# A change to a kernel

A Trainium2 kernel in raw Bass. Each change is traced through the code before it is run; then its result is given, and at the end why.

## The inputs

The reference program's inputs, by name, type and shape:

~~~text
x: float32 [64, 64, 128]
ctx_1024: float32 [64, 64, 128]
mask_Bx1x1xS2_bf1: bool [64, 1, 1, 64]
g_xattn: float32 [2]
g_ffn: float32 [2]
L0_xattn_Wq: float32 [128, 128]
L0_xattn_bq: float32 [128]
L0_xattn_Wqa: float32 [128, 16]
L0_xattn_bqa: float32 [16]
L0_xattn_Wk: float32 [128, 128]
L0_xattn_bk: float32 [128]
L0_xattn_Wka: float32 [128, 16]
L0_xattn_bka: float32 [16]
L0_xattn_Wv: float32 [128, 128]
L0_xattn_bv: float32 [128]
L0_xattn_Wt: float32 [128, 128]
L0_xattn_bt: float32 [128]
L0_xattn_Wp: float32 [128, 128]
L0_xattn_bp: float32 [128]
L0_ffn_W_router: float32 [128, 8]
L0_ffn_b_router: float32 [8]
L0_ffn_W1: float32 [8, 128, 512]
L0_ffn_b1: float32 [8, 512]
L0_ffn_W2: float32 [8, 512, 128]
L0_ffn_b2: float32 [8, 128]
L1_xattn_Wq: float32 [128, 128]
L1_xattn_Wk: float32 [128, 128]
L1_xattn_Wv: float32 [128, 128]
L1_xattn_Wo: float32 [128, 128]
L1_ffn_router_w: float32 [8, 128]
L1_ffn_w1: float32 [8, 128, 512]
L1_ffn_w2: float32 [8, 512, 128]
~~~

## The kernel

This version passes the check below. Parts that the changes do not touch are left out, as marked.

~~~python
from contextlib import ExitStack
import concourse.bass as bass
from concourse import mybir
ALU = mybir.AluOpType
ACT = mybir.ActivationFunctionType
F32 = mybir.dt.float32
F16 = mybir.dt.float16
U32 = mybir.dt.uint32
I32 = mybir.dt.int32
U8 = mybir.dt.uint8
AX = mybir.AxisListType.X
ds = bass.ds
P = 128
D = 128
SEQ = 64
NB = 64
NTOK = NB * SEQ
NT = NTOK // P
CT_TILES = 4
CHUNK = CT_TILES * P
NC = NTOK // CHUNK
NP = NC // 2
CB = CHUNK // SEQ
H, DH = 16, 8
HP = H // 2
HG = 4
E, FF, TOPK = 8, 512, 2
# ... lines 28 to 32 left out
TILES = (SLOTS // TILE + E, SLOTS // TILE)
# ... lines 34 to 43 left out
QK_SCALE = (float(DH) ** -0.5, 1.0)
MASKED = -60000.0
STORED = 32
# ... lines 47 to 49 left out
XS_LEAD = 8
# ... lines 51 to 54 left out
def build(nc, A, out):
    ctx = ExitStack()
    with ctx:
        def sb(name, shape, dt=F32):
            return ctx.enter_context(nc.sbuf_tensor(name, shape, dt))
        def sem(name):
            return ctx.enter_context(nc.semaphore(name))
# ... lines 62 to 65 left out
        mask_dram = nc.dram_tensor("mask_row", [NT, P], F16).ap()
        X = sb("X", [P, NT, D + E])
        XN = sb("XN", [P, NT, D])
        W = sb("W", [P, 11, D])
        wq, wqT, wk, wkT, wv, wtT, wp, wq1T, wk1T, wv1T, wo1T = (W[:, i, :] for i in range(11))
# ... lines 71 to 81 left out
        ident = sb("ident", [P, P])
# ... lines 83 to 99 left out
        rstd = sb("rstd", [P, NT])
        std = sb("std", [P, NT])
        lpart = sb("lpart", [P, CT_TILES, E])
        nwt = sb("nwt", [P, 2, 2 * CT_TILES])
# ... lines 104 to 118 left out
        zrow = sb("zrow", [P, ROW16], F16)
# ... lines 120 to 125 left out
        big1 = sb("big1", [P, 80, E])
# ... lines 127 to 140 left out
        mask16 = sb("mask16", [NT, P], F16)
# ... lines 142 to 147 left out
        def at(kb, shape, dt=F32):
            size = {F32: 4, U32: 4, F16: 2}[dt]
            n = 1
            for s in shape:
                n *= s
            a = int(kb * 256)
            assert a + n * size // 4 <= WORK // 4, (kb, shape)
            v = work[:, a:a + n * size // 4]
            if dt is not F32:
                v = v.bitcast(dt)
            names = "abcdef"[:len(shape)]
            if len(shape) > 1:
                v = v.rearrange(f"p ({' '.join(names)}) -> p {' '.join(names)}",
                                **{k: s for k, s in zip(names[1:], shape[1:])})
            return v
# ... lines 163 to 182 left out
        kb16 = at(84, [H])
# ... lines 184 to 186 left out
        smx = at(84.75, [H])
        ssum = at(84.85, [16])
        srec = at(84.95, [16])
# ... lines 190 to 196 stand in the diff
        yrow = at(18.5, [XS_LEAD, 2, D])
        yc = at(44, [4, CT_TILES, TOPK, D])
        fixs = at(104, [7, ROW16], F16)
        qmask = at(0, [2, HG, HG, CHUNK], F16)
        kmask = at(77.5, [2, HG, HG, CHUNK], F16)
# ... lines 202 to 211 stand in the diff
        v9 = at(68, [2, CT_TILES, H, 2, DH + 1])
        xnT1 = at(40, [2, CHUNK])
        q16 = [w[:, 2 * s * CHUNK:2 * (s + 1) * CHUNK].rearrange("p (h n) -> p h n", h=2)
               for w, s in ((w1l, 0), (w1l, 1), (w1h, 0), (w1h, 1), (w1h, 2), (w1h, 3), (w1l, 2), (w1l, 3))]
        k16 = at(28, [NC, 2, CHUNK], F16)
        pack_more = at(4, [2, CT_TILES, TOPK, ROW16], F16)
        w1raw1 = w2[:, 3 * HG * CHUNK // 2:3 * HG * CHUNK // 2 + 2 * FF].rearrange("p (u n) -> p u n", u=2)
        pexp = XN[:, NT // 2:NT, :].rearrange("p (u t) d -> p u (t d)", u=2)
        PS = ctx.enter_context(nc.psum_tensor("PS", [P, 8, 512], F32))
        PF = PS[:, :, :].rearrange("p b n -> p (b n)")
        def banks(b, n):
            return PF[:, b * 512:b * 512 + n]
        w_late = sem("w_late")
# ... lines 225 to 237 left out
        att_ps, x1_done = sem("att_ps"), sem("x1_done")
# ... lines 239 to 245 left out
        tails = sem("tails")
        zero, filled = sem("zero"), sem("filled")
# ... lines 248 to 253 left out
        ff = {k: [sem(f"f_{k}{u}") for u in range(n)] for k, n in
              (("xin", XS_LEAD), ("xT", 2), ("xT_sb", 2), ("up", 2), ("hid", 2), ("y", 2), ("yrow", 2), ("turn", 1),
               ("stored", XS_LEAD), ("biased", 1))}
        rounds = [TILES[l] // XS_LEAD for l in range(2)]
        before = [0, rounds[0]]
        y_sum = sem("y_sum")
        x_ff = [sem(f"x_ff{l}") for l in range(2)]
        xn3, x3t_ps, x3t_sb = sem("xn3"), sem("x3t_ps"), sem("x3t_sb")
        qk_ps, qk_hi, qk_lo = sem("qk_ps"), sem("qk_hi"), sem("qk_lo")
        qk_out = [sem(f"qk_out{u}") for u in range(2)]
        mask_rows, mask_T, mask_sb, mask_out = (sem(f"mask_{k}") for k in ("rows", "T", "sb", "out"))
        blank, xnT1_read = sem("blank"), sem("xnT1_read")
# ... lines 266 to 272 stand in the diff
        s_ps, s_max = sem("s_ps"), sem("s_max")
        n_ready, nT_ps, nT_sb = sem("n_ready"), sem("nT_ps"), sem("nT_sb")
# ... lines 275 to 277 left out
        stored = sem("stored")
        YC = (6, 4)
# ... lines 280 to 305 left out
        def pair(p):
            return slice(2 * p * CT_TILES, (2 * p + 2) * CT_TILES)
# ... lines 308 to 323 left out
        def slots(l, c):
            return tiles(c if l == 0 else c % 4)
# ... lines 326 to 342 left out
        q_out, Q_STORED = x_in, 3 * 16 + PART_STORES
        QK_LOADS = 3 + HG
# ... lines 345 to 351 stand in the diff
                .rearrange("p b (s n) -> p b s n", s=2)
        def by_bank(x):
# ... lines 354 to 357 left out
        GROUPS = (NP, NP + 1)
        ROUTE = {"norm": (12, 20, 28, 33, 36), "choose": (13, 21, 28, 34, 37), "normed": (14, 22, 29, 34, 37),
# ... lines 360 to 364 left out
        def max_stored(engine):
            for term in range(2):
                diag = nmax_dram[term].rearrange("j b n -> (j b) n")[0:HG * HG:HG + 1, :]
                engine.dma_start(diag.rearrange("j (m n) -> m j n", n=P), nmaxT[64 * term:64 * term + 64, :]).then_inc(n_out, 16)
# ... lines 369 to 372 left out
        WEIGHTED_PS, TURNED_PS, HEADS_PS = PS[:, 4, 0:HG * SEQ], PS[:, 4, 2 * P:3 * P], PS[:, 5, 0:H * (DH + 1)]
        @block.gpsimd
        def _(pool):
# ... lines 376 to 410 left out
            g.memset(zrow[:], 0.0).then_inc(zero, 1)
# ... lines 412 to 417 left out
            for e in range(2):
                g.dma_start(w1raw[:, e, :], A["w1_0"][e]).then_inc(w1_in[0][e], 16)
# ... lines 420 to 434 left out
            def experts(l):
                def step(i, q):
                    pool.wait_ge(ff["yrow"][q % 2], (i + before[l]) * (XS_LEAD // 2) + q // 2 + 1)
                    g.tensor_tensor(turn[:, q:q + 1], lane[0:1, :], lane[0:1, :], ALU.mult).then_inc(ff["turn"][0], 1)
                    for u in range(2):
                        g.indirect_dma_start(
                            ys[l], bass.IndirectOffsetOnAxis(xin[:, q, u, :].bitcast(U32)[:, D:D + 1], 0),
                            yrow[:, q, u, :], None).then_inc(ff["stored"][q], 16)
                expert_tiles(pool, l, step)
            pool.wait_ge(fold_in, 4)
            g.tensor_copy(X[:, :, D:DE], bc(crow_lg, 1, NT))
            for e in range(E):
# ... lines 447 to 451 left out
                g.dma_start(w1raw[:, e % 2, :], A["w1_0"][e]).then_inc(w1_in[0][e % 2], 16)
# ... lines 453 to 483 left out
        def load_rows(sp, l, i_tile, q):
            for u in range(2):
                r = sp.value_load(rows_i[0:1, ds(i_tile * 2 + u, 1)], min_val=0, max_val=XS_ROWS - P)
                sp.dma_start(xin[:, q, u, :].bitcast(U32), xs[l][ds(r, P), :]).then_inc(ff["xin"][q], 16)
# ... lines 488 to 493 left out
        def _(sp):
# ... lines 495 to 498 left out
            for c in range(NC):
                sp.dma_start(X[:, tiles(c), 0:D], x_rows[:, tiles(c), :]).then_inc(x_in[c], 16)
                sp.dma_start(ctx_tok[:, tiles(c), :], c_rows[:, tiles(c), :]).then_inc(x_in[c], 16)
                if c == 1:
                    sp.dma_start(W[:], A["W"].rearrange("w i o -> i w o")).then_inc(w_in, 16)
                    sp.dma_start(wa[:], A["wa"].rearrange("w i o -> i w o")).then_inc(w_in, 16)
                    sp.dma_start(wr[:], A["wr"].rearrange("w i o -> i w o")).then_inc(w_in, 16)
                    sp.dma_start(brb[:], A["br"].partition_broadcast(P)).then_inc(w_in, 16)
                    sp.dma_start(bcol[:], A["bcol"]).then_inc(w_in, 16)
                    sp.dma_start(bacol[:], A["bacol"]).then_inc(w_in, 16)
# ... lines 509 to 515 stand in the diff
            sp.wait_ge(zero, 1)
            sp.dma_start(nmax_dram.rearrange("t j b n -> (t j b n)").rearrange("(p m n) -> p m n", p=P, m=2),
                         bc(zrow[:, 0:D * 2], 1, 2)).then_inc(filled, 16)
            def keys_stored(c):
                sp.wait_ge(qk_lo, c + 1)
# ... lines 521 to 531 stand in the diff
                sp.wait_ge(*scattered(0, u))
            def experts(l):
                def step(i, q):
                    wait(sp, ff["stored"][q], (i + before[l]) * STORED)
                    load_rows(sp, l, i * XS_LEAD + q, q)
                for q in range(0 if l == 0 else HEAD, XS_LEAD):
                    step(0, q)
                with sp.Fori(1, rounds[l]) as i:
                    for q in range(XS_LEAD):
                        step(i, q)
                if l == 0:
                    for c in range(NC // 2, NC):
                        keys_stored(c)
                for q in range(XS_LEAD):
                    sp.wait_ge(ff["stored"][q], STORED * (before[l] + rounds[l]))
            def y_load(l, c):
                rows, s_, _ = y_slot(l, c)
                if c >= YC[l]:
# ... lines 550 to 556 stand in the diff
            sp.dma_start(q3[96:97, :, :, :].rearrange("p u r n -> p (u r n)").rearrange("p (m n) -> p m n", n=P),
# ... lines 558 to 565 stand in the diff
            def load_keys(c):
                u = c % 2
                sp.wait_ge(k_blank, u + 1)
                if c >= 2:
                    sp.wait_ge(s_ps, CT_TILES * (c - 1))
                if c >= 3:
                    sp.wait_ge(st_ps, CT_TILES * (c - 2))
                sp.dma_start(k3[0:QK_ROWS, c % 3, :, :], qk_dram[1][c]).then_inc(qk_in[u], 16)
                blocks(kmask, 1, c, qk_in[u])
                row = mask_dram[tiles(c), :].rearrange("s p -> (s p)").unsqueeze(0).unsqueeze(1)
                sp.dma_start(kmask[96:97, u, :, :, :].rearrange("o j r n -> o (j r) n"),
                             row.broadcast_to([1, H, CHUNK])).then_inc(qk_in[u], 16)
            def load_queries(c):
# ... lines 579 to 585 stand in the diff
            def load_max(c):
                sp.wait_ge(nT_sb, c + 1)
                sp.wait_ge(n_in, 16 * c)
                max_stored(sp)
                if c >= 2:
                    sp.wait_ge(st_ps, CT_TILES * (c - 1))
                sp.wait_ge(n_out, 32 * (c + 1))
                max_loaded(sp, c)
            def w1_load(e):
# ... lines 595 to 622 stand in the diff
                         A["w2_1"].rearrange("e (c p) d -> p e c d", p=P)).then_inc(w2_in, 16)
            sp.wait_ge(table, 2)
# ... lines 625 to 629 left out
            experts(1)
            for c in range(NC):
                y_load(1, c)
            sp.wait_ge(stored, 16 * NC)
        @block.tensor
        def _(pe):
            t = nc.tensor
            def mm(o, lhsT, rhs, start=True, stop=True):
                return t.matmul(o, lhsT, rhs, start=start, stop=stop, skip_group_check=True)
# ... lines 639 to 646 left out
            mm(PS[:, 5, D:D + 1], wa32[:, 0, :, :].rearrange("p j h -> p (j h)"), bcol[:, 0:1]).then_inc(fold_ps, 1)
            def q_logits(c):
# ... lines 649 to 651 left out
                mm(PS[j:j + 32, 6 + c // 4, :], wqqa, xnT[:, cols(c)]).then_inc(soft["logits"], 1)
# ... lines 653 to 676 left out
            def weights_transposed(r, a):
                pe.wait_ge(soft["weights"], 2 * r + a + 1)
                if (r, a) == (1, 1):
                    pe.wait_ge(x1_done, 3)
# ... lines 681 to 685 left out
            def pool_(r, a):
# ... lines 687 to 689 left out
                if (r, a) == (1, 1):
                    pe.wait_ge(x1_done, 4)
# ... lines 692 to 697 left out
                mm(PS[:, 4 + a, :], w, xp[:, a * 512:(a + 1) * 512]).then_inc(soft["projected"], 1)
# ... lines 699 to 744 left out
            def key_parts(c):
                pe.wait_ge(u_done, NC)
                if c >= 2:
                    pe.wait_ge(qk_lo, c - 1)
                mm(PS[:, BANK_K[c % 2], :], wk1T, ctT[:, cols(c)]).then_inc(qk_ps, 1)
# ... lines 750 to 773 left out
            def experts(l):
# ... lines 775 to 832 left out
                down(n - 1, XS_LEAD - 1, expert(TILES[l] - 1))
            experts(0)
            pe.wait_ge(mask_rows, 1)
            t.transpose(PS[:, 4, 0:NT], mask_f[:], ident[0:NT, 0:NT]).then_inc(mask_T, 1)
            def query_transposed(c):
# ... lines 838 to 863 stand in the diff
                    pe.wait_ge(qk_in[c % 2], 16 * QK_LOADS * (c // 2 + 1))
                if T >= 1:
                    pe.wait_ge(s_max, T)
                for b in range(2):
                    q_ = slice(s * P + b * SEQ, s * P + (b + 1) * SEQ)
                    for r in range(HG):
                        ins = mm(PF[b * SEQ:(b + 1) * SEQ, r * 256:(r + 1) * 256], q3[0:97, c % 2, r, q_],
                                 kmask[0:97, c % 2, :, r, q_])
                ins.then_inc(s_ps, 1)
            def scores_by_key(T):
                c, s = T // CT_TILES, T % CT_TILES
                if s == 0:
                    pe.wait_ge(qm_in[c % 2], 16 * HG * (c // 2 + 1))
# ... lines 877 to 885 left out
            def weigh(T):
                c, s = T // CT_TILES, T % CT_TILES
                pe.wait_ge(p_done, T + 1)
                if s == 0:
                    pe.wait_ge(v9_sb, c + 1)
# ... lines 891 to 911 left out
            def heads_transposed(T):
# ... lines 913 to 916 left out
                t.transpose(TURNED_PS, onorm, ident[:]).then_inc(oT_ps, 1)
            def project_heads(T):
                pe.wait_ge(oT_sb, T + 1)
                if T >= 1:
                    pe.wait_ge(x3_done, T)
                mm(PS[:, 6, 0:DE], oT[:, T % 2, :], wox[:]).then_inc(o_ps, 1)
# ... lines 923 to 936 stand in the diff
                    heads_by_query(g - 2)
                if 0 <= g - 3 < NT:
                    heads_transposed(g - 3)
                if 0 <= g - 4 < NT:
                    project_heads(g - 4)
# ... lines 942 to 952 stand in the diff
                    for s in range(CT_TILES):
                        T = k * CT_TILES + s
                        ins = mm(PS[:, 7, s * D:(s + 1) * D], ctT[:, T * P:(T + 1) * P], wv1T)
                    ins.then_inc(v9_ps, 1)
                for k in route_at("rank", g):
                    pe.wait_ge(v9_sb, min(2 * k + 5, NC))
                    route_rank(1, k)
            route_total(1)
            experts(1)
        @block.scalar
        def _(act):
# ... lines 964 to 966 left out
            def load(c):
                act.wait_ge(xt_ps, c + 1)
                a.activation(xnT[:, cols(c)], PS[:, XT_BANK[c], :], ACT.Copy).then_inc(xt_done, 1)
                act.wait_ge(c_ps, c + 1)
                a.activation(ctT[:, cols(c)], PS[:, CT_BANK[c], :], ACT.Copy).then_inc(c_done, 1)
            def fold_copied():
                act.wait_ge(fold_ps, 2)
                a.activation(foldT.rearrange("p i d -> p (i d)"), PS[:, 4, :], ACT.Copy).then_inc(gates, 1)
            def route_high(l, c):
# ... lines 976 to 978 left out
                a.activation(pack_of(l, c)[:, :, 0, 0:D], XN[:, slots(l, c), :], ACT.Copy).then_inc(pack_hi, 1)
            def route_copy(l, c):
                act.wait_ge(pack_lo, l * NC + c + 1)
                a.activation(pack_of(l, c)[:, :, 1, 0:2 * D], pack_of(l, c)[:, :, 0, 0:2 * D], ACT.Copy).then_inc(rt[l]["packed"], 1)
            def route_exp(l, p):
                act.wait_ge(gap, l * NP + p + 1)
                a.activation(wexp[:, group(l, p)], wdif[:, group(l, p)], ACT.Exp).then_inc(gap_exp, 1)
            for step, m, n in ORDER:
# ... lines 987 to 989 left out
                elif step == "exp":
                    act.wait_ge(soft["shifted"], 2 * m + n + 1)
                    a.activation(se[:, half], sl[:, half], ACT.Exp, scale=float(DH) ** -0.5).then_inc(soft["exp"], 1)
                elif step == "pooled":
                    act.wait_ge(soft["pooled"], 2 * m + n + 1)
                    a.activation(xp[:, half], PS[:, 2 + n, :], ACT.Copy).then_inc(soft["pooled_sb"], 1)
                elif step == "keys":
                    act.wait_ge(gsem["ps"], m + 1)
                    act.wait_ge(consts, 2)
                    a.activation(g32[:, m * NB // 2:(m + 1) * NB // 2, 0:H], PS[:, 2 + m, :].rearrange("p (b h) -> p b h", h=H),
                                 ACT.Copy).then_inc(gsem["sb"], 1)
                elif step == "fold" and m == 0:
                    fold_copied()
                elif step == "keyparts":
                    for c in (2 * m, 2 * m + 1):
                        act.wait_ge(qk_ps, c + 1)
                        act.wait_ge(soft["head_prod"], 4)
                        a.activation(k16[:, c, 0, :], PS[:, BANK_K[c % 2], :], ACT.Copy).then_inc(qk_hi, 1)
# ... lines 1008 to 1014 left out
            def experts(l):
                f, i0 = ff, before[l]
                act.wait_ge(table, l + 1)
                act.wait_ge(w_late, 16 * NL)
                def step(i, q):
                    v, m = q % 2, (i + i0) * (XS_LEAD // 2) + q // 2
                    act.wait_ge(f["up"][v], m + 1)
                    wait(act, f["y"][v], m)
                    b = 2 + 2 * v
                    if l == 0:
                        e = act.value_load(eidx_i[0:1, l, ds(i * XS_LEAD + q, 1)], min_val=0, max_val=E - 1)
                        for c in range(FC):
                            ins = a.activation(hid[:, v, c, :], PF[:, b * 512 + c * TILE:b * 512 + (c + 1) * TILE],
                                               ACT.Relu, bias=b1[:, ds(e * FC + c, 1)], scale=1 / WSCALE)
                    else:
                        ins = a.activation(hid[:, v, :, :].rearrange("p c n -> p (c n)"), banks(b, 1024),
                                           ACT.Gelu, scale=1 / WSCALE)
                    ins.then_inc(f["hid"][v], 1)
                expert_tiles(act, l, step)
            experts(0)
            act.wait_ge(mask_T, 1)
            a.activation(mask_bias[:], PS[:, 4, 0:NT], ACT.Copy).then_inc(mask_sb, 1)
            act.wait_ge(ff["stored"][XS_LEAD - 1], STORED * rounds[0])
            def blanked(m, s_):
                a.activation(m.rearrange("p j r n -> p (j r n)").rearrange("p (m n) -> p m n", n=2 * D),
# ... lines 1040 to 1057 stand in the diff
                if 0 <= T < NT:
                    act.wait_ge(st_ps, T + 1)
# ... lines 1060 to 1068 stand in the diff
                T = g - 3
                if 0 <= T < NT:
# ... lines 1071 to 1073 left out
                    a.activation(oT[:, T % 2, :], TURNED_PS, ACT.Copy).then_inc(oT_sb, 1)
                k = chunk_at(g, 3 - LEAD)
                if k is not None:
                    act.wait_ge(nT_ps, k + 1)
                    if k >= 1:
                        act.wait_ge(n_out, 32 * k)
                    a.activation(nmaxT, PS[:, 7, 0:P // 2].bitcast(F16), ACT.Copy).then_inc(nT_sb, 1)
                    if k == 0:
# ... lines 1082 to 1087 stand in the diff
                    act.wait_ge(blank, 1)
                    if k >= 2:
                        act.wait_ge(av_ps, CT_TILES * (k - 1))
                    for hb in range(2):
                        ph = slice(hb * 64, hb * 64 + 64)
                        ins = a.activation(v9[ph, k % 2, :, :, hb, 0:DH].rearrange("p s h d -> p (s h) d"),
                                           PS[ph, 7, :].rearrange("p (n d) -> p n d", d=DH), ACT.Copy)
                    ins.then_inc(v9_sb, 1)
                    if k == 0:
                        act.wait_ge(q_blank, 1)
# ... lines 1098 to 1106 left out
            for c in range(NC):
                act.wait_ge(x_ff[1], c + 1)
                act.dma_start(out_rows[:, tiles(c), :], X[:, tiles(c), 0:D]).then_inc(stored, 16)
        @block.vector
        def _(dve):
            n = [0]
            v_ = nc.vector
            def link(ins):
                n[0] += 1
                ins.then_inc(dve_step, 1)
# ... lines 1117 to 1127 stand in the diff
                x, y, z = nwt[:, 0, 0:w], rstd[:, t], nwt[:, 1, 0:w]
                link(v_.tensor_scalar(x, mv[:, t, 1], EPS, None, ALU.add))
                link(v_.tensor_scalar(y.bitcast(I32), x.bitcast(I32), -0.5, float(0x5F3759DF), ALU.mult, ALU.add))
                link(v_.scalar_tensor_tensor(out=z, in0=y, scalar=-0.5 * RS_SCALE, in1=y, op0=ALU.mult, op1=ALU.mult))
                link(tt(z, z, x, ALU.mult))
                link(v_.scalar_tensor_tensor(out=y, in0=z, scalar=1.5 * RS_SCALE, in1=y, op0=ALU.add, op1=ALU.mult))
                link(tt(z, y, y, ALU.mult))
# ... lines 1135 to 1140 stand in the diff
                    ins = v_.tensor_scalar(XN[:, slot + s, :], X[:, T, 0:D], mv[:, T, 0:1], rstd[:, T:T + 1],
                                           ALU.subtract, ALU.mult)
                    if s % CT_TILES == CT_TILES - 1:
# ... lines 1144 to 1150 stand in the diff
                o = slice(e * FF, (e + 1) * FF)
                link(v_.tensor_scalar(w1h[:, o], raw[:, e % 2, :], WSCALE, None, ALU.mult))
                v_.scalar_tensor_tensor(out=w1l[:, o], in0=raw[:, e % 2, :], scalar=WSCALE, in1=w1h[:, o],
                                        op0=ALU.mult, op1=ALU.subtract).then_inc(w1_lo[l], 1)
            def load(c):
# ... lines 1156 to 1160 left out
                if c == 0:
                    dve.wait_ge(w_in, 16 * NW)
                    dve.wait_ge(consts, 1)
                    v_.tensor_copy(wa32[:, :, :, 0:H], bc(wa[:], 2, 4)).then_inc(fold_in, 1)
# ... lines 1165 to 1185 left out
            def shift(r, a):
# ... lines 1187 to 1198 left out
                tt(g3, g3, bc(mx, 2, SEQ), ALU.subtract).then_inc(soft["shifted"], 1)
            def weights(r, a):
# ... lines 1201 to 1205 left out
                tt(e3, e3, bc(srec[:, g_], 2, SEQ), ALU.mult).then_inc(soft["weights"], 1)
# ... lines 1207 to 1215 left out
            def heads(r, a):
# ... lines 1217 to 1224 left out
                if r == 0:
                    tt(gp[:, b_, :], bc(wa[:, 1, :], 1, NB // 2), bc(pq[:, b_], 2, H), ALU.mult).then_inc(gsem["moving"], 1)
# ... lines 1227 to 1273 left out
            def route_rows(l, p):
                t = group(l, p)
                a_, b2 = rtmp[:, 0, 0:width(t), :], rtmp[:, 1:3, 0:width(t), :]
# ... lines 1277 to 1347 left out
            for step, m, a in ORDER:
# ... lines 1349 to 1368 left out
                elif step == "keyparts":
                    for c in (2 * m, 2 * m + 1):
                        dve.wait_ge(qk_hi, c + 1)
                        tt(k16[:, c, 1, :], PS[:, BANK_K[c % 2], :], k16[:, c, 0, :], ALU.subtract)\
                            .then_inc(qk_lo, 1)
# ... lines 1374 to 1377 left out
                elif step == "rows":
# ... lines 1379 to 1382 left out
                elif step == "scale":
                    scaled_values(m)
                elif step == "add":
# ... lines 1386 to 1392 stand in the diff
                f, i0 = ff, before[l]
                def parts(i, q):
                    v, m = q % 2, (i + i0) * (XS_LEAD // 2) + q // 2
                    dve.wait_ge(f["xT"][v], m + 1)
                    wait(dve, f["up"][v], m)
                    v_.tensor_copy(xgT[:, v, :, :].rearrange("p h n -> p (h n)"), PS[:, v, 0:TILE].bitcast(F16))\
                        .then_inc(f["xT_sb"][v], 1)
                def result(i, q):
                    v, m = q % 2, (i + i0) * (XS_LEAD // 2) + q // 2
                    dve.wait_ge(f["y"][v], m + 1)
                    if not (isinstance(i, int) and i + i0 == 0):
                        dve.wait_ge(f["turn"][0], (i + i0 - 1) * XS_LEAD + q + 1)
                        dve.wait_ge(f["stored"][q], (i + i0) * STORED)
                    y = PS[:, 6 + v, 0:2 * D].rearrange("p (u d) -> p u d", u=2)
                    if l == 0:
                        e = dve.value_load(eidx_i[0:1, l, ds(i * XS_LEAD + q, 1)], min_val=0, max_val=E - 1)
                        tt(yrow[:, q, :, :], y, bc(b2b[:, ds(e * D, D)], 1, 2), ALU.add).then_inc(f["biased"][0], 1)
                        dve.wait_ge(f["biased"][0], i * XS_LEAD + q + 1)
                        y = yrow[:, q, :, :]
                    for u in range(2):
                        w = xin[:, q, u, :].bitcast(F32)[:, D + 1:D + 2]
                        ins = v_.tensor_scalar(yrow[:, q, u, :], y[:, u, :], w, None, ALU.mult)
                    ins.then_inc(f["yrow"][v], 1)
                def round_(i, first, last):
                    for q in range(XS_LEAD):
                        if q < XS_LEAD - 1:
                            parts(i, q + 1)
                        elif not last:
                            parts(i + 1, 0)
                        if q >= 1:
                            result(i, q - 1)
                        elif not first:
                            result(i - 1, XS_LEAD - 1)
                rounds_ = TILES[l] // XS_LEAD
                parts(0, 0)
                round_(0, True, False)
                with dve.Fori(1, rounds_ - 1) as i:
                    round_(i, False, False)
                round_(rounds_ - 1, False, True)
                result(rounds_ - 1, XS_LEAD - 1)
            def combine(l, c):
                rows, s_, value = y_slot(l, c)
                x = X[:, tiles(c), 0:D]
                if l == 0:
                    dve.wait_ge(y_sum, c + 1)
                else:
                    dve.wait_ge(s_, value)
# ... lines 1440 to 1449 stand in the diff
            link(v_.tensor_scalar(mask_f[:], mask_f[:], -1.0, None, ALU.add))
            v_.tensor_scalar(mask_f[:], mask_f[:], BIG, None, ALU.mult).then_inc(mask_rows, 1)
            v_.tensor_scalar(wox[:], wox[:], gt[:, 1:2], None, ALU.mult)
            link(v_.memset(cum16[:], 0.0))
            link(v_.memset(v9, 0.0))
# ... lines 1455 to 1473 stand in the diff
                if 0 <= T < NT:
                    dve.wait_ge(o_ps, T + 1)
                    tt(X[:, T, :], X[:, T, :], PS[:, 6, 0:DE], ALU.add).then_inc(x3_done, 1)
                T = g - 3
                if 0 <= T < NT:
# ... lines 1479 to 1481 left out
                    if T >= 1:
                        dve.wait_ge(oT_ps, T)
# ... lines 1484 to 1502 stand in the diff
                    route_lg(1, k)
                for k in route_at("choose", g):
# ... lines 1505 to 1508 left out
                    route_rows(1, k)
                    route_weights(1, k)
# ... lines 1511 to 1518 stand in the diff
            route_table(1)
            experts(1)
            for c in range(NC):
                combine(1, c)
_OUT = ((NB, SEQ, D), "float32")
def kernel(**inputs):
# ... lines 1525 to 1553 left out
    A, feed = {}, {}
    for name, a in arrays.items():
        a = np.ascontiguousarray(a)
        feed[f"in_{name}"] = a
        A[name] = nc.dram_tensor(f"in_{name}", a.shape, mybir.dt.from_np(a.dtype), kind="ExternalInput").ap()
# ... lines 1559 to 1562 left out
~~~

## The check

Each version is built for the chip and then run in the instruction-level simulator with its race detector on. The run must end, and the outputs must be finite and agree with the reference within bounds. A version can fail by a data race, a semaphore race, a deadlock, NaN or inf, wrong values, a read of memory that it has not written, or a refusal by the build. The simulator fills memory that was never written with NaN and refuses most reads of bytes that still belong to an earlier tile. The race detector takes semaphore waits and drains, with what follows from them, as order. Queue order serves between TensorE's matmuls and transposes, except in the row-tile case below; on another engine it does not order a compute instruction's write after an earlier compute instruction's read, whatever the distance. It also counts as data races, when nothing orders them, two engines on one PSUM bank and 32-partition quadrant, reads included; two matmuls from different row tiles of one tiling mode into one bank and quadrant; and two Pool instructions in which different Q7 cores both read or both write the same 16 partitions, the cores being counted from each operand's start partition. A wait on an engine's compute instruction covers its earlier compute instructions. Most reads of SBUF or PSUM bytes last written under another tensor's name are refused, padding included.

## Change 1, to the kernel above

~~~diff
--- before.py
+++ after.py
@@ -190,7 +190,7 @@
         uT = at(85.5, [2, CHUNK])
         w1raw = at(90, [2, FF])
         padt = at(94, [E, 2, ROW16], F16)
-        b2b = at(104, [E * D])
+        b2b = at(44, [E * D])
         xin = at(0, [XS_LEAD, 2, ROW16], F16)
         xgT = at(8.25, [2, 2, TILE], F16)
         hid = at(10.25, [2, FC, TILE])
@@ -202,10 +202,11 @@
         oTs = at(44, [2, 4 * SEQ])
         q3 = at(32, [2, HG, CHUNK], F16)
         k3 = w2[:, 0:3 * HG * CHUNK // 2].bitcast(F16).rearrange("p (u r n) -> p u r n", u=3, r=HG)
-        rmaxq = at(48, [2, CT_TILES, H])
-        nmax = at(48.5, [CT_TILES * H])
-        nmax16 = at(48.75, [2, CT_TILES * H], F16)
-        nmaxT = at(49, [P], F16)
+        maxf = big1[:].rearrange("p a e -> p (a e)")
+        rmaxq = maxf[:, 0:128].rearrange("p (u s h) -> p u s h", u=2, s=CT_TILES)
+        nmax = maxf[:, 128:192]
+        nmax16 = maxf[:, 192:256].bitcast(F16).rearrange("p (u n) -> p u n", u=2)
+        nmaxT = maxf[:, 256:320].bitcast(F16)
         orec = at(49.25, [H])
         onorm = at(49.5, [H * DH])
         oT = at(50.5, [2, P])
@@ -266,7 +267,7 @@
         ones_in = sem("ones_in")
         qk_in = [sem(f"qk_in{u}") for u in range(2)]
         qm_in = [sem(f"qm_in{u}") for u in range(2)]
-        q_blank, k_blank = sem("q_blank"), sem("k_blank")
+        q_blank, q_blank1, k_blank = sem("q_blank"), sem("q_blank1"), sem("k_blank")
         n_out = sem("n_out")
         n_in = sem("n_in")
         v9_ps, v9_sb = sem("v9_ps"), sem("v9_sb")
@@ -345,7 +346,8 @@
         LEAD = 6
         G0, G1 = -LEAD - 2, NT + 10
         BANK_RANK = (6, 7)
-        BANK_Q, BANK_K, BANK_X3, BANK_LG = (2, 5), (4, 5), (3, 4), 6
+        BANK_K, BANK_LG = (4, 5), 6
+        BANK_X3, BANK_Q = (3, 4, 3, 4, 3, 4, 5, 7), (2, 5, 2, 5, 5, 7, 5, 7)
         RANK0, TOTAL0 = 320, 384
         def attended_ps(c):
             return banks(2 * (c % 2), 1024).rearrange("p (b n) -> p b n", b=2)[:, :, 0:2 * DEE]\
@@ -509,7 +511,6 @@
                     sp.dma_start(bpb[:], A["bp"].partition_broadcast(P)).then_inc(w_in, 16)
                     sp.dma_start(g4[:], A["g"].partition_broadcast(P)).then_inc(w_in, 16)
             sp.dma_start(b1[:], A["b1"]).then_inc(w_late, 16)
-            sp.dma_start(b2b, A["b2"].partition_broadcast(P)).then_inc(w_late, 16)
             sp.dma_start(mask_u8[:], A["mask"]).then_inc(w_late, 16)
             sp.dma_start(w2[:].rearrange("p (e c d) -> p e c d", e=E, c=FC),
                          A["w2_0"].rearrange("e (c p) d -> p e c d", p=P)).then_inc(w_late, 16)
@@ -521,11 +522,15 @@
                 parts_store(1, c, k16[:, c, :, :], qk_out[c % 2])
             for c in range(NC // 2):
                 keys_stored(c)
+            sp.wait_ge(x1_done, NC)
+            sp.dma_start(b2b, A["b2"].partition_broadcast(P)).then_inc(w_late, 16)
             sp.wait_ge(table, 1)
             sp.wait_ge(consts, 3)
             for e in range(E):
                 r = sp.value_load(tail_i[0:1, e:e + 1], min_val=0, max_val=XS_ROWS - TILE)
                 sp.dma_start(xs[0][ds(r, TILE), :].rearrange("(u p) n -> p u n", p=P), padt[:, e, :, :].bitcast(U32)).then_inc(tails, 16)
+            sp.wait_ge(mask_rows, 1)
+            sp.dma_start(mask_dram, mask16[:]).then_inc(mask_out, 16)
             sp.wait_ge(tails, 16 * E)
             sp.wait_ge(spare, 16)
             for u in range(4):
@@ -550,7 +555,7 @@
                     sp.wait_ge(x_ff[l], c - YC[l] + 1)
                 sp.dma_start(rows.rearrange("p s k d -> p s (k d)"), y_rows(l, c)).then_inc(s_, 16)
             experts(0)
-            for c in range(NC):
+            for c in range(YC[0]):
                 y_load(0, c)
             for u in range(2):
                 sp.wait_ge(qk_out[u], PART_STORES * (NC // 2))
@@ -558,8 +563,6 @@
                          bc(ones16[0:1, :], 1, 2 * HG * CHUNK // P)).then_inc(ones_in, 16)
             sp.dma_start(k3[96:104, :, :, :].rearrange("p u r n -> p (u r n)").rearrange("p (m n) -> p m n", n=P),
                          bc(ones16[0:8, :], 1, 3 * HG * CHUNK // P)).then_inc(ones_in, 16)
-            sp.wait_ge(mask_rows, 1)
-            sp.dma_start(mask_dram, mask16[:]).then_inc(mask_out, 16)
             def blocks(dst, which, c, s_):
                 for j in range(HG):
                     sp.dma_start(dst[j:QK_ROWS:HG, c % 2, j, :, :], qk_dram[which][c, j:QK_ROWS:HG]).then_inc(s_, 16)
@@ -579,7 +582,7 @@
                 sp.wait_ge(q_out[c], Q_STORED)
                 sp.dma_start(q3[0:QK_ROWS, c % 2, :, :], qk_dram[0][c]).then_inc(qk_in[c % 2], 16)
             def load_blocks(c):
-                sp.wait_ge(q_blank, c % 2 + 1)
+                sp.wait_ge((q_blank, q_blank1)[c % 2], 1)
                 if c >= 2:
                     sp.wait_ge(st_ps, CT_TILES * (c - 1))
                 blocks(qmask, 0, c, qm_in[c % 2])
@@ -595,28 +598,42 @@
                 if e >= 2:
                     sp.wait_ge(w1_lo[1], e - 1)
                 sp.dma_start(w1raw1[:, e % 2, :], A["w1_1"][e]).then_inc(w1_in[1][e % 2], 16)
-            sp.wait_ge(mask_out, 16)
-            sp.wait_ge(ones_in, 32)
-            for c in range(2):
-                load_keys(c)
-            for c in range(NC):
+            def queries_stored(c):
                 sp.wait_ge(qk_lo, NC + c + 1)
                 parts_store(0, c, q16[c], q_out[c])
-                if c == 1:
-                    for k in range(2):
-                        load_queries(k)
-                    load_blocks(0)
-                elif c == 3:
-                    load_blocks(1)
-            for c in range(NC):
+            sp.wait_ge(mask_out, 16)
+            load_keys(0)
+            y_load(0, 6)
+            y_load(0, 7)
+            load_keys(1)
+            queries_stored(0)
+            queries_stored(1)
+            sp.wait_ge(ones_in, 32)
+            load_queries(0)
+            load_queries(1)
+            load_blocks(0)
+            queries_stored(2)
+            load_keys(2)
+            load_queries(2)
+            queries_stored(3)
+            load_blocks(1)
+            queries_stored(4)
+            queries_stored(5)
+            w1_load(0)
+            for c in range(1, NC):
                 if c >= 2:
                     load_blocks(c)
-                if c >= 1:
-                    load_max(c)
+                load_max(c)
+                if c == 1:
+                    w1_load(1)
                 if c + 2 < NC:
                     load_keys(c + 2)
                     load_queries(c + 2)
-                w1_load(c)
+                if c == 1:
+                    queries_stored(6)
+                    queries_stored(7)
+                else:
+                    w1_load(c)
             sp.wait_ge(st_ps, NT)
             sp.wait_ge(w1_lo[1], E)
             sp.dma_start(w2[:].rearrange("p (e c d) -> p e c d", e=E, c=FC),
@@ -838,26 +855,33 @@
                 pe.wait_ge(xn3, c + 1)
                 if c >= 2:
                     pe.wait_ge(x3t_sb, c - 1)
+                if c >= 6:
+                    pe.wait_ge(qk_lo, NC + c - 1)
+                if c == 7:
+                    pe.wait_ge(nT_sb, 2)
                 for s in range(CT_TILES):
-                    ins = t.transpose(PS[:, BANK_X3[c % 2], s * P:(s + 1) * P], XN[:, c * CT_TILES + s, :], ident[:])
+                    ins = t.transpose(PS[:, BANK_X3[c], s * P:(s + 1) * P], XN[:, slots(1, c).start + s, :], ident[:])
                 ins.then_inc(x3t_ps, 1)
             def query_projected(c):
-                if c >= 2:
-                    pe.wait_ge(qk_lo, NC + c - 1)
+                if 2 <= c < 5:
+                    pe.wait_ge(qk_lo, NC + (0, 0, 1, 2, 4)[c])
+                if c == 5:
+                    pe.wait_ge(v9_sb, 1)
                 pe.wait_ge(x3t_sb, c + 1)
-                mm(PS[:, BANK_Q[c % 2], :], wq1T, xnT1[:, c % 2, :]).then_inc(qk_ps, 1)
+                mm(PS[:, BANK_Q[c], :], wq1T, xnT1[:, c % 2, :]).then_inc(qk_ps, 1)
                 for s in range(CT_TILES):
                     T = c * CT_TILES + s
                     ins = mm(PS[:, BANK_LG, T * E:(T + 1) * E], xnT1[:, c % 2, s * P:(s + 1) * P], wrc[:, 1, :])
                 ins.then_inc(xnT1_read, 1)
-            def query(p):
+            def queries_transposed(p):
                 query_transposed(2 * p)
                 query_transposed(2 * p + 1)
+            def queries_projected(p):
                 query_projected(2 * p)
                 query_projected(2 * p + 1)
             pe.wait_ge(mask_sb, 1)
-            for p in range(NP - 1):
-                query(p)
+            queries_transposed(0)
+            queries_projected(0)
             def scores(T):
                 c, s = T // CT_TILES, T % CT_TILES
                 if s == 0:
@@ -923,14 +947,22 @@
             for g in range(G0, G1):
                 if 0 <= g < NT:
                     if g == 0:
-                        pe.wait_ge(qk_lo, 2 * NC)
-                        pe.wait_ge(zero, 1)
-                        mm(WEIGHTED_PS, zrow[:, 0:P], zrow[:, 0:HG * SEQ])
+                        pe.wait_ge(x3t_sb, 5)
+                        pe.wait_ge(qk_lo, NC + 3)
                     scores_by_key(g)
+                if g == 0:
+                    queries_projected(2)
                 if 0 <= g + LEAD < NT:
                     scores(g + LEAD)
                 if g == -LEAD:
-                    query(NP - 1)
+                    queries_transposed(1)
+                if g == -1:
+                    queries_transposed(2)
+                if g == 1:
+                    pe.wait_ge(zero, 1)
+                    mm(WEIGHTED_PS, zrow[:, 0:P], zrow[:, 0:HG * SEQ])
+                if g == 2:
+                    pe.wait_ge(qk_lo, 2 * NC)
                 if 0 <= g - 1 < NT:
                     weigh(g - 1)
                 if 0 <= g - 2 < NT:
@@ -942,11 +974,18 @@
                 k = chunk_at(g, 3 - LEAD)
                 if k is not None:
                     pe.wait_ge(n_ready, k + 1)
+                    if k == 1:
+                        pe.wait_ge(qk_lo, NC + 6)
                     before_rank = (g - 15) // 8 + 1
                     if before_rank >= 1:
                         pe.wait_ge(rt[1]["rank_read"], before_rank)
                     t.transpose(PS[:, 7, 0:P // 2].bitcast(F16), nmax16.rearrange("p k n -> p (k n)"), ident16[:])\
                         .then_inc(nT_ps, 1)
+                if g == 3 - LEAD:
+                    queries_projected(1)
+                if g == 1:
+                    queries_transposed(3)
+                    queries_projected(3)
                 k = chunk_at(g, -2)
                 if k is not None:
                     pe.wait_ge(nT_sb, k + 1)
@@ -1040,18 +1079,21 @@
                              bc(zrow[:, 0:2 * D], 1, HG * HG * CHUNK // (2 * D)), ACT.Copy).then_inc(s_, 1)
             for u in range(2):
                 act.wait_ge(qk_out[u], PART_STORES * (NC // 2))
-            for u in range(2):
-                blanked(qmask[:, u, :, :, :], q_blank)
-            for p in range(NP):
+            blanked(qmask[:, 0, :, :, :], q_blank)
+            def queries_transposed(p):
                 for c in (2 * p, 2 * p + 1):
                     act.wait_ge(x3t_ps, c + 1)
                     if c >= 2:
                         act.wait_ge(xnT1_read, c - 1)
-                    a.activation(xnT1[:, c % 2, :], PS[:, BANK_X3[c % 2], :], ACT.Copy).then_inc(x3t_sb, 1)
+                    a.activation(xnT1[:, c % 2, :], PS[:, BANK_X3[c], :], ACT.Copy).then_inc(x3t_sb, 1)
+            def queries_high(p):
                 for c in (2 * p, 2 * p + 1):
                     act.wait_ge(qk_ps, NC + c + 1)
-                    a.activation(q16[c][:, 0, :], PS[:, BANK_Q[c % 2], :], ACT.Copy, scale=QK_SCALE[0])\
+                    a.activation(q16[c][:, 0, :], PS[:, BANK_Q[c], :], ACT.Copy, scale=QK_SCALE[0])\
                         .then_inc(qk_hi, 1)
+            queries_transposed(0)
+            queries_high(0)
+            queries_transposed(1)
             act.wait_ge(mask_sb, 1)
             for g in range(G0, G1):
                 T = g
@@ -1060,9 +1102,15 @@
                     if T >= 2:
                         act.wait_ge(av_ps, T - 1)
                     a.activation(pexp[:, T % 2, :], banks(2, 1024), ACT.Exp, bias=mask_bias[:, T:T + 1]).then_inc(p_done, 1)
+                if g == -1:
+                    queries_transposed(2)
+                if g == 0:
+                    queries_high(2)
                 T = g - 1
                 if 0 <= T < NT:
                     act.wait_ge(av_ps, T + 1)
+                    if T == 0:
+                        act.wait_ge(x_ff[0], 7)
                     if T >= 2:
                         act.wait_ge(head_ps, T - 1)
                     a.activation(oTs[:, T % 2, :], WEIGHTED_PS, ACT.Copy).then_inc(av_sb, 1)
@@ -1082,6 +1130,11 @@
                         act.wait_ge(nT_sb, 1)
                         act.wait_ge(filled, 16)
                         max_stored(act)
+                if g == 3 - LEAD:
+                    queries_high(1)
+                if g == 1:
+                    queries_transposed(3)
+                    queries_high(3)
                 k = chunk_at(g, -2)
                 if k is not None:
                     act.wait_ge(v9_ps, k + 1)
@@ -1117,11 +1170,12 @@
                 dve.wait_ge(dve_step, n[0])
             def tt(o, x, y, op):
                 return v_.tensor_tensor(o, x, y, op)
-            def norm_scale(t):
-                w = t.stop - t.start
+            def norm_stats(t):
                 for T in range(t.start, t.stop):
                     ins = v_.bn_stats(stats[:, T, :], X[:, T, 0:D])
                 link(ins)
+            def norm_root(t):
+                w = t.stop - t.start
                 for T in range(t.start, t.stop):
                     ins = v_.bn_aggr(mv[:, T, :], stats[:, T, :])
                 link(ins)
@@ -1135,6 +1189,11 @@
                 link(tt(z, z, x, ALU.mult))
                 link(v_.scalar_tensor_tensor(out=z, in0=z, scalar=-RS_MID, in1=z, op0=ALU.add, op1=ALU.mult))
                 link(v_.scalar_tensor_tensor(out=y, in0=z, scalar=RS_LOW, in1=y, op0=ALU.add, op1=ALU.mult))
+            def norm_scale(t):
+                norm_stats(t)
+                norm_root(t)
+            def norm_std(t):
+                tt(std[:, t], nwt[:, 0, 0:t.stop - t.start], rstd[:, t], ALU.mult)
             def norm_rows(t, slot, done):
                 for s in range(t.stop - t.start):
                     T = t.start + s
@@ -1144,7 +1203,7 @@
                         ins.then_inc(done, 1)
             def norm(t, slot, done):
                 norm_scale(t)
-                tt(std[:, t], nwt[:, 0, 0:t.stop - t.start], rstd[:, t], ALU.mult)
+                norm_std(t)
                 norm_rows(t, slot, done)
             def split_w1(l, raw, e):
                 dve.wait_ge(w1_in[l][e % 2], 16 * (e // 2 + 1))
@@ -1386,7 +1445,7 @@
                     residual(m)
             def parts_of_projection(c):
                 dve.wait_ge(qk_hi, NC + c + 1)
-                v_.scalar_tensor_tensor(out=q16[c][:, 1, :], in0=PS[:, BANK_Q[c % 2], :],
+                v_.scalar_tensor_tensor(out=q16[c][:, 1, :], in0=PS[:, BANK_Q[c], :],
                                         scalar=QK_SCALE[0], in1=q16[c][:, 0, :],
                                         op0=ALU.mult, op1=ALU.subtract).then_inc(qk_lo, 1)
             def experts(l):
@@ -1440,10 +1499,6 @@
                     link(tt(x, x, rows[:, :, 1, :], ALU.add))
                 tt(x, x, rows[:, :, 0, :], ALU.add).then_inc(x_ff[l], 1)
             dve.wait_ge(x1_done, NC)
-            v_.memset(kmask[:, 0, :, :, :], 0.0).then_inc(k_blank, 1)
-            experts(0)
-            dve.wait_ge(tails, 16 * E)
-            v_.memset(kmask[:, 1, :, :, :], 0.0).then_inc(k_blank, 1)
             dve.wait_ge(w_late, 16 * NL)
             link(v_.tensor_copy(mask_f[:], mask_u8[:]))
             v_.tensor_scalar(mask16[:], mask_f[:], -1.0, -MASKED, ALU.add, ALU.mult)
@@ -1455,19 +1510,66 @@
             for hb in range(2):
                 ins = v_.memset(v9[hb * 64:hb * 64 + 64, :, :, :, hb, DH:DH + 1].rearrange("p u s h n -> p (u s h) n"), 1.0)
             ins.then_inc(blank, 1)
-            for p in range(NP):
-                for c in (2 * p, 2 * p + 1):
-                    combine(0, c)
+            v_.memset(kmask[:, 0, :, :, :], 0.0).then_inc(k_blank, 1)
+            dve.wait_ge(tails, 16 * E)
+            v_.memset(kmask[:, 1, :, :, :], 0.0).then_inc(k_blank, 1)
+            experts(0)
+            for q in range(XS_LEAD):
+                dve.wait_ge(ff["stored"][q], STORED * rounds[0])
+            v_.memset(qmask[:, 1, :, :, :], 0.0).then_inc(q_blank1, 1)
+            def maxima(T):
+                c, s = T // CT_TILES, T % CT_TILES
+                dve.wait_ge(s_ps, T + 1)
+                v_.tensor_reduce(rmaxq[:, c % 2, s, :], banks(0, 1024).rearrange("p (h k) -> p h k", h=H),
+                                 AX, ALU.max).then_inc(s_max, 1)
+                if s == CT_TILES - 1:
+                    dve.wait_ge(s_max, T + 1)
+                    if c >= 1:
+                        dve.wait_ge(nT_ps, c)
+                    link(v_.tensor_scalar(nmax.rearrange("p (r s j) -> p s r j", j=HG, r=HG),
+                                          rmaxq[:, c % 2, :, :].rearrange("p s (r j) -> p s r j", r=HG),
+                                          -1.0, None, ALU.mult))
+                    link(v_.tensor_copy(nmax16[:, 0, :], nmax))
+                    tt(nmax16[:, 1, :], nmax, nmax16[:, 0, :], ALU.subtract).then_inc(n_ready, 1)
+            def query_rows(p):
+                if p >= 2:
+                    dve.wait_ge(x3t_ps, 2 * p - 2)
+                norm_std(pair(p))
+                norm_rows(pair(p), slots(1, 2 * p).start, xn3)
+            for p in range(2):
+                combine(0, 2 * p)
+                combine(0, 2 * p + 1)
                 dve.wait_ge(x_ff[0], 2 * p + 2)
-                norm(pair(p), pair(p).start, xn3)
-                if p >= 1:
-                    parts_of_projection(2 * p - 2)
-                    parts_of_projection(2 * p - 1)
-            for g in range(G0, G1):
-                k = g + LEAD - 1
-                if k in (0, 1):
-                    parts_of_projection(NC - 2 + k)
-                if k == 2:
+                norm_stats(pair(p))
+                if p == 1:
+                    parts_of_projection(0)
+                    parts_of_projection(1)
+                norm_root(pair(p))
+                if p == 1:
+                    maxima(0)
+                query_rows(p)
+            maxima(1)
+            combine(0, 4)
+            maxima(2)
+            combine(0, 5)
+            maxima(3)
+            dve.wait_ge(x_ff[0], 6)
+            norm_stats(pair(2))
+            maxima(4)
+            parts_of_projection(2)
+            parts_of_projection(3)
+            norm_root(pair(2))
+            maxima(5)
+            query_rows(2)
+            combine(0, 6)
+            combine(0, 7)
+            dve.wait_ge(x_ff[0], 8)
+            norm_stats(pair(3))
+            parts_of_projection(4)
+            parts_of_projection(5)
+            norm_root(pair(3))
+            for g in range(G1):
+                if g == 2:
                     dve.wait_ge(xnT1_read, NC)
                     tt(X[:, :, D:DE], PS[:, BANK_LG, 0:NT * E].rearrange("p (t e) -> p t e", e=E), bc(std[:], 2, E), ALU.mult)
                 T = g - 5
@@ -1484,19 +1586,12 @@
                     tt(onorm.rearrange("p (h d) -> p h d", d=DH), o[:, :, 0:DH], bc(orec, 2, DH), ALU.mult).then_inc(o_norm, 1)
                 T = g + LEAD
                 if 0 <= T < NT:
-                    c, s = T // CT_TILES, T % CT_TILES
-                    dve.wait_ge(s_ps, T + 1)
-                    v_.tensor_reduce(rmaxq[:, c % 2, s, :], banks(0, 1024).rearrange("p (h k) -> p h k", h=H),
-                                     AX, ALU.max).then_inc(s_max, 1)
-                    if s == CT_TILES - 1:
-                        dve.wait_ge(s_max, T + 1)
-                        if c >= 1:
-                            dve.wait_ge(nT_ps, c)
-                        link(v_.tensor_scalar(nmax.rearrange("p (r s j) -> p s r j", j=HG, r=HG),
-                                              rmaxq[:, c % 2, :, :].rearrange("p s (r j) -> p s r j", r=HG),
-                                              -1.0, None, ALU.mult))
-                        link(v_.tensor_copy(nmax16[:, 0, :], nmax))
-                        tt(nmax16[:, 1, :], nmax, nmax16[:, 0, :], ALU.subtract).then_inc(n_ready, 1)
+                    maxima(T)
+                if g == 0:
+                    query_rows(3)
+                if g == 1:
+                    parts_of_projection(6)
+                    parts_of_projection(7)
                 for k in route_at("norm", g):
                     dve.wait_ge(x3_done, group(1, k).stop)
                     norm_scale(group(1, k))
@@ -1511,8 +1606,8 @@
                 for c in route_at("pack", g):
                     route_pack(1, c)
                 k = chunk_at(g, 3)
-                if k == 0:
-                    for c in range(NC):
+                if k is not None and k % 2 == 0:
+                    for c in ((0, 2), (1, 3), (4, 6), (5, 7))[k // 2]:
                         dve.wait_ge(q_out[c], Q_STORED)
                 if k is not None:
                     split_w1(1, w1raw1, k)
~~~

### Trace

1. Hunks in order.
- `b2b` moves from 104 to 44 KiB.
- `rmaxq`, `nmax`, `nmax16` and `nmaxT` move from 48-49.25 KiB into `big1` words 0-319.
- `q_blank1` is added.
- `BANK_X3` and `BANK_Q` become eight-entry tables over banks 2, 3, 4, 5 and 7.
- The `b2b` load moves behind `x1_done`, and the `mask_dram` store moves before `experts(0)`.
- SP now issues `y_load(0, 6)` and `(0, 7)` late. `load_blocks` waits on one of two blank semaphores. The order of key, query and w1 loads is rewritten.
- PE transposes and projections are split and spread over g = -6, -3, -1, 0 and 1, with new bank waits.
- ACT blanks only `qmask` half 0 and gets matching splits plus a wait on `x_ff[0]`.
- DVE splits its norm, sets masks, v9 and both kmask halves before `experts(0)`, blanks `qmask` half 1 after it, and interleaves `maxima`. The `q_out` waits are grouped in pairs.

2. Work map in KiB. `b2b` has 1024 words, 44-48. `k16` has 8·2·512 halves, 16 KiB, so 28-44. Chunk c takes 28+2c to 30+2c. `xnT1` is 40-44 and `q3` is 32-40. `yc` is 44-60, `v9` 68-77. `kmask` is 77.5-93.5 and 93.5-109.5. `qmask` is 0-16 and 16-32. `b2b` therefore misses `k16`. Its reader, DVE's bias add, runs in `experts(0)`, behind DVE's wait on `w_late`. Later `yc` loads come after SP waits every `stored`, each of which follows the bias add. What used 44-48 before `x1_done` is left out.

3. Does the delayed `b2b` load close a cycle? DVE waits `x1_done, NC` and then `w_late, 16 * NL`. SP waits `x1_done, NC` before it issues the load, and its `keys_stored(0..3)` need only earlier DVE parts. SP then issues the `tails` stores and waits `mask_rows`. DVE raises `mask_rows` before it waits `tails, 16 * E`. No cycle. The early memset of `kmask` half 1 covers `padt` at 94-102.125, and that `tails` wait closes it. The new `b2b` place is outside this half.

4. PE banks, first trips. c=0,1 use X3 banks 3,4 and Q banks 2,5. At g=-6 `queries_transposed(1)` waits `x3t_sb` 1 and 2 for banks 3,4. At g=-3 `query_projected(2)` waits `qk_lo` 9 and c=3 waits 10, freeing banks 2 and 5. At g=-1 c=4,5 wait `x3t_sb` 3 and 4. At g=0 `x3t_sb, 5` and `qk_lo, NC + 3` free banks 3 and 2 for the key-side scores. c=4 goes to bank 5 after `qk_lo` 12. c=5 goes to bank 7 after `v9_sb, 1`.

5. Middle trip, g=1. `WEIGHTED_PS` in bank 4 follows PE's wait for `x3t_sb` 6 in the c=5 projection. The maxima transpose into bank 7 waits `qk_lo` 14. Chunk 6 enters bank 5 after `qk_lo` 13, and chunk 7 enters bank 7 after `nT_sb, 2`. Their projections reuse those banks after `x3t_sb` 7 and 8. At g=2 `qk_lo, 2 * NC` frees bank 5 for the heads. The bank changes close.

6. Do the three engines block each other? DVE does `maxima(0)`, then rows 2,3. PE at g=-6 issues score 0 before it needs those rows. DVE `maxima(4)` needs only queries 0,1, which SP loads before `queries_stored(2)`. PE raises `qk_ps` 11,12 at g=-3 and ACT answers with `queries_high(1)` in its g=-3 turn, so DVE gets parts 2,3. Parts 4,5 need ACT after exp 0, whose input PE gives at g=0 before `queries_projected(2)`. Parts 6,7 need g=1 on all three; DVE has done `maxima(7)` and `query_rows(3)` first. ACT sets `nT_sb` 2 before it waits on `x3t_ps` 8. SP's `load_max(1)` then goes on, and `load_keys(3)` waits `st_ps` 4, reached at g=3. No cycle in the printed lines.

7. XN slots: `query_rows(2)` writes tiles 0-7 after `x3t_ps` 2, and `query_rows(3)` tiles 8-15 after 4. `pexp` owns 16-31. For the w1 split, k=0 waits for q16 0 and 2, which are slice 0 of w1l and w1h; k=2 waits 1,3; k=4 waits 4,6; k=6 waits 5,7. All match the 1024-column slices.

8. `yc` against attention buffers: with `YC[0]` = 6, chunk 6 reuses the place of chunk 0, plausibly 44-48, and `oTs` at 44-46 waits `x_ff[0], 7`. `orec` and `onorm` are written by DVE after its `x_ff[0], 8`. `y_slot` itself is left out. Whether route scratch touches `big1` words 0-319 is also in lines left out.

9. The moved blanking of `qmask` half 1, 16-32 KiB. Earlier tenants include `hid` 16-18.25, `yrow` 18.5-26.5 and `k16` chunks 0 and 1 at 28-32. The DVE lines are `dve.wait_ge(ff["stored"][q], STORED * rounds[0])` for each q, then `v_.memset(qmask[:, 1, :, :, :], 0.0).then_inc(q_blank1, 1)`. `stored` covers `yrow` and, through the y chain, `hid`. What covers `k16`?

10. The readers are SP's `parts_store(1, c, k16[:, c, :, :], qk_out[c % 2])` for c = 0 and 1. Their completion is counted only on `qk_out`. The old order had ACT wait `act.wait_ge(qk_out[u], PART_STORES * (NC // 2))` for both u and then blank both halves. That wait stays on ACT ahead of half 0 alone; the half 1 write has left it. SP waits `qk_out` only after it issues the six `y_load`s.

11. Could another wait carry the order? `tails` and `xin` loads are later DMAs of SP, and DVE reaches their completion through `tails` and `stored`. The Trainium skill's DMA page says completion is not FIFO per issuing engine and that only the completion semaphore tells a DMA has finished, so those later completions do not cover the key stores. ACT's `qk_out` wait comes after its `experts(0)` share. DVE's memset needs nothing ACT does afterwards, since PE and DVE expert work ended before. No printed SP, Pool, PE or DVE line between those stores and the memset waits on `qk_out`. The body of `parts_store` is left out, but its semaphore is consumed by the later explicit waits. The write to bytes 28-32 KiB against the DMA reads stays unordered.

12. Rest: `load_keys(0)` before `ones_in` writes rows below 96 of `k3`, if `QK_ROWS` stays under 96. Scores also wait for queries loaded after `ones_in, 32`. The first `load_blocks(1)` properly waits `q_blank1`.

13. Weighing: banks, counts and engine order close. The one open access is the DVE memset of `qmask` half 1 over `k16` chunks 0 and 1 without `qk_out`. In time the stores are likely long finished, so values would hold; a detector that goes by semaphore waits should report it. The forecast is a data race, with unseen lines as the remaining doubt.

Verdict before the run: it fails with a data race (chance of passing: 27 in 100).

### Result

The version passed the check. It also gave the right result on a Trainium2 chip.

## Why change 1 passed

A near version failed with a data race:

~~~text
PsumBankConflict: PSUM bank conflict (core 0): Activation READ(PS) and the earlier PE WRITE(PS) both use PSUM bank 3, partitions 0-31, and nothing orders them: the earlier instruction is PE instruction #1423 and engine Activation is only synchronized with PE instructions through #1415.
Prior Instruction I-5653 :  PE Matmult out=[dt.float32@PS_set+1792:[[4096, 64], [1, 256]]] in=[dt.float16@work_set+1536:[[56064, 104], [2048, 4], [1, 64]], dt.float16@w2_set+1536:[[8192, 104], [1, 64]]] start_tensor_calc=True stop_tensor_calc=True tile_size=(128, 64) tile_position=(0, 0) 
[cut]
~~~

From that version to this one:

~~~diff
--- before.py
+++ after.py
@@ -947,4 +947,7 @@
             for g in range(G0, G1):
                 if 0 <= g < NT:
+                    if g == 0:
+                        pe.wait_ge(x3t_sb, 5)
+                        pe.wait_ge(qk_lo, NC + 3)
                     scores_by_key(g)
                 if g == 0:
~~~

The easiest break is bank 3 at g = 0. At g = -1 PE transposes chunks 4 and 5 into `BANK_X3` banks 3 and 4, and ACT copies them out. `scores_by_key(0)` then writes banks 2 and 3. `pe.wait_ge(x3t_sb, 5)` holds it until the fifth ACT copy, chunk 4, has finished reading bank 3. `pe.wait_ge(qk_lo, NC + 3)` does the same for chunk 2's projection in bank 2.

The near version lacks both lines. Its message names a PE write at `PS_set+1792`, which is 2·512 + 3·256, so bank 3, r = 3 of the first query block. An Activation read of that bank is ordered with PE only through #1415. That read is likely chunk 4's copy, which waits for `x3t_ps` 5. The count fits: four transposes of chunk 5 and four score matmuls lead from #1415 to #1423. What the missing `qk_lo` wait alone would cause was not run.

The deciding rule, from the check and the Trainium skill's PSUM page, is that two engines may not use one bank and quadrant unordered, even at different columns.

The trace in hindsight. Step 11 went wrong, and the forecast in step 13 rests on it; what step 10 reports of the printed waits is true. It took "completion is not FIFO per issuing engine" to leave the key stores open. The hazard at 28-32 KiB is a DVE write after DMA reads. The Trainium skill's DMA page says that when a later descriptor on one engine's queue completes, an earlier one has finished reading, though perhaps not writing.

SP issues `keys_stored(0)` and `keys_stored(1)` before `load_rows`. Each row load covers 128 partitions, so it uses all 16 engines of SP's row. The wait on `ff["stored"][q]` before the memset follows from those loads, so the stores' reads are over. This was findable from the printed order and that rule. That the checker accepted it by this path is likely; no message says so. The passing version shows no such fault.

Step 4 did close the real risk, with the right two waits.

To carry over. When a blanking memset moves away from the explicit wait on an earlier DMA that reads the same bytes, check whether a later DMA on the same queue and all the same engines is waited for; that covers the earlier reads. When PSUM banks are rotated among phases, find for each new writer the wait on the bank's last reader.
